# Multi-scale ReLU linear attention followed by non-local softmax attention

A Trainium2 kernel in raw Bass, and a series of changes to it. Each change is traced through the code, then its result is given.

The kernel is fully unrolled raw engine code for four images of 128 channels by 16 by 16 pixels, with one instruction stream per engine, and counting semaphores order all cross-engine work. The first layer projects K, Q and V on the tensor engine and runs ReLU linear attention once on the plain tokens. It runs it a second time on tokens made by a 5x5 depthwise plus grouped pointwise convolution, which is fed by planes stored to DRAM and reloaded as shifted slots. The second layer computes theta, phi and fused values per image, then a softmax with the row maximum subtracted, and adds the result to the residual. Eight PSUM banks named `bank[0]` to `bank[7]` are reused across phases, and gpsimd prepares borders, masks and part of the convolution weights.

## The inputs

The reference program's inputs, by name, type and shape:

~~~text
x: float32 [4, 128, 16, 16]
L0_conv_w_qkv: float32 [384, 128, 1, 1]
L0_conv_w_dw: float32 [384, 1, 5, 5]
L0_conv_w_pw: float32 [384, 8, 1, 1]
L0_conv_w_proj: float32 [128, 256, 1, 1]
L1_conv_W_theta: float32 [64, 128]
L1_conv_b_theta: float32 [64]
L1_conv_W_phi: float32 [64, 128]
L1_conv_b_phi: float32 [64]
L1_conv_W_fuse: float32 [128, 128]
L1_conv_b_fuse: float32 [128]
~~~

## The kernel

This version passes the check below.

~~~python
from contextlib import ExitStack
import numpy as np
import concourse.bass as bass
from concourse import mybir
F32 = mybir.dt.float32
ALU = mybir.AluOpType
ACT = mybir.ActivationFunctionType
AX_X = mybir.AxisListType.X
P = 128
B, C, H, W = 4, 128, 16, 16
N = H * W
E = 8
HEADS = 16
KINDS = 3
GROUPS = HEADS * KINDS
TAPS = 5
HP, WP = H // 2, W // 2
PR, PCOL = HP + 2, WP + 2
ROW = B * PCOL
PLANE = PR * ROW
WIN = 3
SLOT = HP * ROW
KROWS = WIN * 4 * E
NPIX = B * HP * WP
D = 64
EPS = 1e-15
Q, K, V = 0, 1, 2
ORDER = (K, Q, V)
CHUNKS = {K: (0, 1, 2, 3, 4), Q: (0, 2, 4), V: (0, 2, 4)}
TLEN = GROUPS * TAPS * TAPS
TPAD = TAPS + 1
TSPAN = TPAD + TLEN
TROW = TSPAN + TAPS * TAPS
TFILL = -(-2 * E * TROW // P)
def shape_constants():
    p = np.arange(P)[:, None]
    m = np.arange(P)[None, :]
    same0 = p % HEADS == m % HEADS
    same1 = p // E == m // E
    cross = p // E == m % HEADS
    gather = p == m % 32 // E * 32 + m // 32 * E + m % E
    pick0 = (p % 32 < HEADS) & (p % HEADS == m % HEADS)
    pick1 = (p % 2 == 0) & (p % 32 // 2 == m // E)
    u, py, px = p // 32, p // 16 % 2, p // 8 % 2
    valid = []
    for v in range(WIN):
        for aa, bb in ((0, 0), (0, 1), (1, 0), (1, 1)):
            dy = 2 * u + py - (1 - aa)
            dx = 2 * v + px - (1 - bb)
            valid.append((dy >= 0) & (dy < TAPS) & (dx >= 0) & (dx < TAPS))
    total = (p % E == m[:, :32] % E) & (p // 32 == m[:, :32] // E)
    parts = [same0, same1, pick0, pick1, cross, gather, total, *valid]
    return np.concatenate([np.asarray(a, np.float32) for a in parts], axis=1)
def conv_attention_kernel(nc, x, w_qkv, w_dw, w_pw, w_proj, w_theta, b_theta, w_phi, b_phi,
                          w_fuse, b_fuse, const_in, out):
    with ExitStack() as ctx:
        def sb(name, *shape):
            return ctx.enter_context(nc.sbuf_tensor(name, list(shape), F32))
        def sem(name):
            return ctx.enter_context(nc.semaphore(name))
        xs = sb("xs", P, B, N)
        wqkv_n = sb("wqkv_n", P, KINDS, C)
        wpw_n = sb("wpw_n", P, KINDS, E)
        wproj_n = sb("wproj_n", P, 2 * P)
        wfuse_n = sb("wfuse_n", P, C)
        wth_n = sb("wth_n", D, C)
        wph_n = sb("wph_n", D, C)
        bth = sb("bth", D, 1)
        bph = sb("bph", D, 1)
        bfu = sb("bfu", P, 1)
        bth_s = sb("bth_s", D, 1)
        ident = sb("ident", P, P)
        consts = sb("consts", P, 6 * P + 32 + 4 * WIN)
        same = [consts[:, 0:P], consts[:, P:2 * P]]
        pick = consts[:, 2 * P:4 * P].rearrange("p (a m) -> p a m", a=2)
        pick_b = sb("pick_b", P, B, 2, P)
        cross, gather = consts[:, 4 * P:5 * P], consts[:, 5 * P:6 * P]
        total = consts[:, 6 * P:6 * P + 32]
        valid = consts[0:KROWS, 6 * P + 32:6 * P + 32 + 4 * WIN]
        warm = sb("warm", P, N)
        wqkv_t = sb("wqkv_t", P, KINDS, P)
        wpw_r = sb("wpw_r", P, KINDS, WIN * 4, E)
        wpw_t = sb("wpw_t", KROWS, GROUPS * E)
        wproj_t = sb("wproj_t", P, 2, P)
        wfuse_t = sb("wfuse_t", P, C)
        wth_t = sb("wth_t", P, D)
        wph_t = sb("wph_t", P, D)
        taps = sb("taps", KROWS, TSPAN)
        wsel = sb("wsel", KROWS, GROUPS, 4 * WIN)
        wconv = sb("wconv", KROWS, KINDS, HEADS, 4 * WIN, E)
        planes = sb("planes", P, KINDS, 4, PLANE)
        slots = sb("slots", KROWS, KINDS, HEADS, SLOT)
        rq = [sb(f"rq{a}", P, B, N) for a in range(2)]
        kt0 = sb("kt0", P, B, 2, P)
        vt0 = sb("vt0", P, B, 2, P)
        conv = sb("conv", P, KINDS, 4, NPIX)
        kt1 = sb("kt1", P, 2, 4, P)
        vt1 = sb("vt1", P, 2, 4, P)
        vk = [sb(f"vk{a}", P, B, P) for a in range(2)]
        ks = [sb(f"ks{a}", P, B, 32) for a in range(2)]
        m2 = [sb(f"m2{a}", P, B, P) for a in range(2)]
        ksum0 = sb("ksum0", P, B)
        ksum1 = sb("ksum1", P, 4, B)
        k_copy = sb("k_copy", P, N)
        den = [sb(f"den{a}", P, N) for a in range(2)]
        rden = [sb(f"rden{a}", P, N) for a in range(2)]
        qs = [sb(f"qs{a}", P, B, N) for a in range(2)]
        x1 = sb("x1", P, B, N)
        theta = sb("theta", D, B, N)
        phi = sb("phi", D, B, N)
        gf = sb("gf", P, B, 2, C)
        nmx = sb("nmx", P, B, 2)
        rs = sb("rs", P, B, 2)
        rrs = sb("rrs", P, B, 2)
        kn, vn = qs[1], x1
        spare = planes[:, :, :, :].rearrange("p k a l -> p (k a l)")
        pr = spare[:, 0:2 * B * N].rearrange("p (b q n) -> p b q n", b=B, q=2)
        pt = spare[:, 2 * B * N:4 * B * N].rearrange("p (b k n) -> p b k n", b=B, k=2)
        pn = conv[:, :, :, :].rearrange("p k r n -> p (k r n)")[:, 0:2 * B * N].rearrange(
            "p (b q n) -> p b q n", b=B, q=2)
        ys = kt0[:, :, :, :].rearrange("p b t c -> p b (t c)")
        bank = [ctx.enter_context(nc.psum_tensor(f"bank{i}", [P, 512], F32)) for i in range(8)]
        taps_d = nc.dram_tensor("taps_d", [P * TFILL], F32, kind="Internal").ap()
        planes_d = [nc.dram_tensor(f"planes_d{k}", [4, P, PLANE], F32, kind="Internal").ap()
                    for k in range(KINDS)]
        ld_wqkv, ld_x, ld_const = sem("ld_wqkv"), sem("ld_x"), sem("ld_const")
        ld_wpw, ld_wproj, ld_wl1, ld_bias = sem("ld_wpw"), sem("ld_wproj"), sem("ld_wl1"), sem("ld_bias")
        taps_cleared, taps_in_dram, ld_taps = sem("taps_cleared"), sem("taps_in_dram"), sem("ld_taps")
        planes_in_dram = [sem(f"planes_in_dram{k}") for k in range(KINDS)]
        ld_slots = {(k, r): sem(f"ld_slots{k}{r}") for k in ORDER for r in CHUNKS[k][:-1]}
        stored = sem("stored")
        border_zero, warm_set, ident_set = sem("border_zero"), sem("warm_set"), sem("ident_set")
        pick_zero, pick_set = sem("pick_zero"), sem("pick_set")
        wconv_pool, wconv_dve, wsel_done = sem("wconv_pool"), sem("wconv_dve"), sem("wsel_done")
        wt_mm, wt_out = sem("wt_mm"), sem("wt_out")
        wpw_copied = sem("wpw_copied")
        wpw_mm, wpw_out = sem("wpw_mm"), sem("wpw_out")
        wpr_mm, wpr_out = sem("wpr_mm"), sem("wpr_out")
        wl1_mm, wl1_out = sem("wl1_mm"), sem("wl1_out")
        nat_mm, nat_act, nat_dve = sem("nat_mm"), sem("nat_act"), sem("nat_dve")
        rq0_act, rq0_dve = sem("rq0_act"), sem("rq0_dve")
        kn_act, kn_dve, vn_act, vn_dve = sem("kn_act"), sem("kn_dve"), sem("vn_act"), sem("vn_dve")
        kt0_mm, vt0_mm, kt0_out = sem("kt0_mm"), sem("vt0_mm"), sem("kt0_out")
        vt0_dve, vt0_act = sem("vt0_dve"), sem("vt0_act")
        vk_mm = [sem(f"vk_mm{a}") for a in range(2)]
        vk_out = [sem(f"vk_out{a}") for a in range(2)]
        den_mm = [sem(f"den_mm{a}") for a in range(2)]
        den_out = [sem(f"den_out{a}") for a in range(2)]
        rden_out = [sem(f"rden_out{a}") for a in range(2)]
        m2_mm = [sem(f"m2_mm{a}") for a in range(2)]
        m2_out = [sem(f"m2_out{a}") for a in range(2)]
        m2_last_out = sem("m2_last_out")
        bc_mm = [sem(f"bc_mm{a}") for a in range(2)]
        qs_out = [sem(f"qs_out{a}") for a in range(2)]
        conv_mm, conv_act, conv_dve = sem("conv_mm"), sem("conv_act"), sem("conv_dve")
        tr_k_mm, tr_v_mm, kt1_out = sem("tr_k_mm"), sem("tr_v_mm"), sem("kt1_out")
        vt1_act, vt1_dve = sem("vt1_act"), sem("vt1_dve")
        natq_mm, rq1_act, rq1_dve = sem("natq_mm"), sem("rq1_act"), sem("rq1_dve")
        proj_mm, x1_out, tot_mm = sem("proj_mm"), sem("x1_out"), sem("tot_mm")
        ks0_sum, ks1_sum, ks_out = sem("ks0_sum"), sem("ks1_sum"), [sem(f"ks_out{a}") for a in range(2)]
        tf_mm, tp_out, gf_out = sem("tf_mm"), sem("tp_out"), [sem(f"gf_out{b}") for b in range(B)]
        bias_scaled, f_mm, nmx_out, exp_out = sem("bias_scaled"), sem("f_mm"), sem("nmx_out"), sem("exp_out")
        rrs_out, pn_out = sem("rrs_out"), sem("pn_out")
        pt_mm, pt_out = sem("pt_mm"), [sem(f"pt_out{b}") for b in range(B)]
        y_mm, y_out = sem("y_mm"), sem("y_out")
        def parity(t, py, px, order="y b x"):
            v = t[:, :, :].rearrange(f"c b (y p x q) -> c p q {order}", p=2, q=2, y=HP, x=WP)
            return v[:, py, px]
        def split(i, order="y b x"):
            return bank[i][:, :].rearrange(f"c (q {order}) -> c q {order}", q=2, b=B, y=HP, x=WP)
        def conv_weights(kind, heads):
            sel = wsel[:, :, :].rearrange("p (h k) w -> p k h w", k=KINDS)[:, kind, heads]
            pw = wpw_t[:, :].rearrange("p (h k o) -> p k h o", k=KINDS, o=E)[:, kind, heads]
            shape = [KROWS, heads.stop - heads.start, 4 * WIN, E]
            return (wconv[:, kind, heads], sel.unsqueeze(3).broadcast_to(shape),
                    pw.unsqueeze(2).broadcast_to(shape))
        def plane_rows(kind, py):
            v = planes[:, kind, 2 * py:2 * py + 2, ROW:PLANE - ROW]
            return v.rearrange("c q (m x) -> c q m x", x=PCOL)[:, :, :, 1:1 + WP]
        def plane_bank(kind, py):
            return bank[NAT[kind][py]][:, :].rearrange("c (q m x) -> c q m x", q=2, x=WP)
        NAT = {K: (4, 5), Q: (0, 3), V: (6, 7)}
        CONV = {K: (0, 3), Q: (1, 2), V: (0, 3)}
        DEN, SUMS, TR = 5, (6, 7), {K: (5, 6), V: (4, 7)}
        SPREAD, VK, M2 = ((4, 7), (1, 2)), ((4, 4), (1, 2)), ((6, 7), (4, 7))
        NATQ = (4, 7)
        FIRST, SECOND = (0, 3, 5, 6), (1, 2, 4, 7)
        def conv_out(kind, half):
            return conv[:, kind, 2 * half:2 * half + 2, :].rearrange("p r n -> p (r n)")
        def tokens(t, pair):
            return t[:, 2 * pair:2 * pair + 2].rearrange("p b t c -> p (b t c)")
        def by_phase(t, pair):
            return t[:, pair].rearrange("p a (h e) -> p h a e", e=E)
        def unbordered(t, py):
            return t[:, :, :].rearrange("c b (p m x) -> c p m b x", p=2, x=WP)[:, py]
        def nat_bank(kind, py):
            return bank[NAT[kind][py]][:, :].rearrange("c (m b x) -> c m b x", b=B, x=WP)
        def v_by_token(pair):
            return (tokens(vt0, pair).rearrange("p (t h e) -> p t e h", e=E, h=HEADS),
                    bank[6 + pair][:, :].rearrange("p (t e h) -> p t e h", e=E, h=HEADS))
        def m2_half(a, pair):
            return (m2[a][:, 2 * pair:2 * pair + 2, :].rearrange("p b c -> p (b c)"), bank[M2[a][pair]][:, 0:2 * P])
        def tr_bank(i):
            return bank[i][:, :].rearrange("p (h a e) -> p h a e", a=4, e=E)
        block = ctx.enter_context(nc.Block())
        @block.sync
        def _(sp):
            sp.dma_start(wqkv_n[:, :, :], w_qkv.rearrange("(n p) c u v -> p n (c u v)", p=P)).then_inc(ld_wqkv, 16)
            sp.wait_ge(warm_set, 1)
            sp.dma_start(taps_d.rearrange("(p t) -> p t", p=P), warm[:, 0:TFILL]).then_inc(taps_cleared, 16)
            sp.dma_start(wpw_n[:, :, :], w_pw.rearrange("(n p) c u v -> p n (c u v)", p=P)).then_inc(ld_wpw, 16)
            sp.wait_ge(taps_cleared, 16)
            for px in range(2):
                rows = taps_d[px * E * TROW:(px + 1) * E * TROW].rearrange("(c t) -> c t", c=E)
                sp.dma_start(rows[:, TPAD - px:TPAD - px + TLEN].rearrange("c (g t) -> g c t", t=TAPS * TAPS),
                             w_dw.rearrange("(g c) o u v -> g c (o u v)", c=E)).then_inc(taps_in_dram, 16)
            def planes_out(i, py):
                sp.wait_ge((nat_act, nat_dve)[py], i + 1)
                a = slice(2 * py, 2 * py + 2)
                sp.dma_start(planes_d[ORDER[i]][a].rearrange("a p l -> p a l"),
                             planes[:, ORDER[i], a, :]).then_inc(planes_in_dram[ORDER[i]], 16)
            def slots_in(kind, n):
                first, end = CHUNKS[kind][n:n + 2]
                heads = slice(4 * first, 4 * end)
                sp.wait_ge(planes_in_dram[kind], 32)
                src = planes_d[kind].rearrange("a (c g) l -> (a c) g l", c=E)
                for u in range(WIN):
                    sp.dma_start(slots[32 * u:32 * (u + 1), kind, heads, :],
                                 src[:, heads, u * ROW:u * ROW + SLOT]).then_inc(ld_slots[kind, first], 16)
            sp.wait_ge(border_zero, 2)
            planes_out(0, 0)
            planes_out(0, 1)
            sp.wait_ge(taps_in_dram, 32)
            src = bass.AP(taps_d.tensor, taps_d.offset, [[TAPS, 2 * WIN], [TROW, 2 * E], [1, TSPAN]])
            sp.dma_start(taps[:, :], src).then_inc(ld_taps, 16)
            planes_out(1, 0)
            slots_in(K, 0)
            slots_in(K, 1)
            slots_in(K, 2)
            planes_out(1, 1)
            slots_in(K, 3)
            planes_out(2, 0)
            slots_in(Q, 0)
            planes_out(2, 1)
            slots_in(Q, 1)
            slots_in(V, 0)
            slots_in(V, 1)
            for b in range(B):
                sp.wait_ge(y_out, b + 1)
                sp.dma_start(out[b].rearrange("c h w -> c (h w)"), ys[:, b, :]).then_inc(stored, 16)
            sp.wait_ge(stored, 16 * B)
        @block.gpsimd
        def _(pool):
            nc.gpsimd.memset(ident[:, :], 0.0).then_inc(ident_set, 1)
            pool.wait_ge(ident_set, 1)
            nc.gpsimd.affine_select(out=ident[:, :], in_=ident[:, :], compare_op=ALU.not_equal, fill=1.0,
                                    base=0, pattern=[[-1, P]], channel_multiplier=1).then_inc(ident_set, 1)
            allp = planes[:, :, :, :].rearrange("c k a l -> c (k a) l")
            rows = allp.rearrange("c a (r l) -> c a r l", r=PR)
            nc.gpsimd.memset(rows[:, :, 0:PR:PR - 1, :], 0.0).then_inc(border_zero, 1)
            cols = allp[:, :, ROW:PLANE - ROW].rearrange("c a (m x) -> c a m x", x=PCOL)
            nc.gpsimd.memset(cols[:, :, :, 0:PCOL:PCOL - 1], 0.0).then_inc(border_zero, 1)
            pool.dma_start(consts[:, :], const_in).then_inc(ld_const, 16)
            nc.gpsimd.memset(pick_b[:, :, :, :], 0.0).then_inc(pick_zero, 1)
            pool.dma_start(bth[:, :], b_theta.rearrange("(p o) -> p o", o=1)).then_inc(ld_bias, 16)
            pool.dma_start(bph[:, :], b_phi.rearrange("(p o) -> p o", o=1)).then_inc(ld_bias, 16)
            pool.dma_start(bfu[:, :], b_fuse.rearrange("(p o) -> p o", o=1)).then_inc(ld_bias, 16)
            pool.wait_ge(ld_const, 16)
            pool.wait_ge(ld_taps, 16)
            for aa in range(2):
                at = TAPS * aa
                src = taps[:, at:at + TLEN].rearrange("p (g t) -> p g t", t=TAPS * TAPS)[:, :, 0:2 * WIN]
                src = src.rearrange("p g (v b) -> p g v b", b=2)
                m = valid.rearrange("p (v a b) -> p a v b", a=2, b=2)[:, aa].unsqueeze(1).broadcast_to([KROWS, GROUPS, WIN, 2])
                dst = wsel[:, :, :].rearrange("p g (v a b) -> p a g v b", a=2, b=2)[:, aa]
                nc.gpsimd.tensor_tensor(dst, src, m, ALU.mult).then_inc(wsel_done, 1)
            pool.wait_ge(pick_zero, 1)
            for b in range(B):
                rows = slice(32 * b, 32 * (b + 1))
                if b:
                    pool.wait_ge(pick_set, b)
                nc.gpsimd.tensor_copy(pick_b[rows, b], pick[rows]).then_inc(pick_set, 1)
            pool.wait_ge(pick_set, B)
            pool.wait_ge(wsel_done, 2)
            pool.wait_ge(wpw_out, 1)
            for kind in (Q, V):
                nc.gpsimd.tensor_tensor(*conv_weights(kind, slice(0, HEADS)), ALU.mult).then_inc(wconv_pool, 1)
        @block.scalar
        def _(act):
            act.dma_start(xs[:, :, :], x.rearrange("b c h w -> c b (h w)")).then_inc(ld_x, 16)
            act.dma_start(wproj_n[:, :], w_proj.rearrange("o c u v -> o (c u v)")).then_inc(ld_wproj, 16)
            act.dma_start(wfuse_n[:, :], w_fuse).then_inc(ld_wl1, 16)
            act.dma_start(wth_n[:, :], w_theta).then_inc(ld_wl1, 16)
            act.dma_start(wph_n[:, :], w_phi).then_inc(ld_wl1, 16)
            act.wait_ge(ld_wpw, 16)
            nc.scalar.activation(wpw_r[:, :, :, :], wpw_n[:, :, :].unsqueeze(2).broadcast_to([P, KINDS, WIN * 4, E]),
                                 ACT.Copy).then_inc(wpw_copied, 1)
            def plain_key_sums(images):
                act.wait_ge(kn_act, 1)
                act.wait_ge(kn_dve, 1)
                for b in images:
                    if b:
                        act.wait_ge(ks0_sum, b)
                    nc.scalar.activation(k_copy[:, :], kn[:, b, :], ACT.Copy, accum_out=ksum0[:, b:b + 1]).then_inc(ks0_sum, 1)
            for i, kind in enumerate(ORDER):
                act.wait_ge(nat_mm, 2 * i + 1)
                nc.scalar.activation(plane_rows(kind, 0), plane_bank(kind, 0), ACT.Copy).then_inc(nat_act, 1)
                if kind == K:
                    nc.scalar.activation(unbordered(kn, 0), nat_bank(K, 0), ACT.Relu).then_inc(kn_act, 1)
                if kind == Q:
                    for px in range(2):
                        nc.scalar.activation(parity(rq[0], 0, px), split(NAT[Q][0])[:, px], ACT.Relu).then_inc(rq0_act, 1)
                    plain_key_sums((0, 1))
                if kind == V:
                    nc.scalar.activation(unbordered(vn, 0), nat_bank(V, 0), ACT.Copy).then_inc(vn_act, 1)
                    plain_key_sums((2, 3))
            for pair in range(2):
                act.wait_ge(kt0_mm, pair + 1)
                nc.scalar.activation(tokens(kt0, pair), bank[4 + pair][:, :], ACT.Copy).then_inc(kt0_out, 1)
            act.wait_ge(vt0_mm, 2)
            nc.scalar.activation(*v_by_token(1), ACT.Copy).then_inc(vt0_act, 1)
            act.wait_ge(wpr_mm, 1)
            nc.scalar.activation(wproj_t[:, :, :].rearrange("p a c -> p (a c)"), bank[1][:, 0:2 * P], ACT.Copy).then_inc(wpr_out, 1)
            act.wait_ge(wl1_mm, 1)
            nc.scalar.activation(wfuse_t[:, :], bank[2][:, 0:C], ACT.Copy).then_inc(wl1_out, 1)
            nc.scalar.activation(wth_t[:, :], bank[2][:, C:C + D], ACT.Copy).then_inc(wl1_out, 1)
            nc.scalar.activation(wph_t[:, :], bank[2][:, C + D:C + 2 * D], ACT.Copy).then_inc(wl1_out, 1)
            for pair in range(2):
                act.wait_ge(m2_mm[0], pair + 1)
                nc.scalar.activation(*m2_half(0, pair), ACT.Copy).then_inc(m2_out[0], 1)
            for i, kind in enumerate(ORDER):
                act.wait_ge(conv_mm, 2 * i + 1)
                nc.scalar.activation(conv_out(kind, 0), bank[CONV[kind][0]][:, :],
                                     ACT.Relu if kind == K else ACT.Copy).then_inc(conv_act, 1)
                if kind == Q:
                    for pair in range(2):
                        act.wait_ge(tr_k_mm, pair + 1)
                        nc.scalar.activation(by_phase(kt1, pair), tr_bank(TR[K][pair]), ACT.Copy).then_inc(kt1_out, 1)
                    act.wait_ge(natq_mm, 1)
                    for bb in range(2):
                        nc.scalar.activation(parity(rq[1], 1, 1 - bb, "b y x"), split(NATQ[0], "b y x")[:, bb],
                                             ACT.Relu).then_inc(rq1_act, 1)
            act.wait_ge(tr_v_mm, 1)
            nc.scalar.activation(by_phase(vt1, 0), tr_bank(TR[V][0]), ACT.Copy).then_inc(vt1_act, 1)
            act.wait_ge(m2_mm[1], 1)
            nc.scalar.activation(*m2_half(1, 0), ACT.Copy).then_inc(m2_out[1], 1)
            act.wait_ge(ld_bias, 48)
            act.wait_ge(bias_scaled, 1)
            def theta_phi(b):
                act.wait_ge(tf_mm, b + 1)
                src = bank[SECOND[b]]
                nc.scalar.activation(theta[:, b, :], src[0:D, 0:N], ACT.Identity, bias=bth_s[:, 0:1],
                                     scale=D ** -0.5).then_inc(tp_out, 1)
                nc.scalar.activation(phi[:, b, :], src[D:2 * D, 0:N], ACT.Identity, bias=bph[:, 0:1]).then_inc(tp_out, 1)
            def values(b):
                act.wait_ge(tf_mm, b + 1)
                nc.scalar.activation(gf[:, b].rearrange("p k c -> p (k c)"), bank[SECOND[b]][:, N:2 * N],
                                     ACT.Copy).then_inc(gf_out[b], 1)
            def exponentials(b):
                act.wait_ge(nmx_out, b + 1)
                for qc in range(2):
                    nc.scalar.activation(pr[:, b, qc, :], bank[FIRST[b]][:, qc * N:(qc + 1) * N], ACT.Exp,
                                         bias=nmx[:, b, qc:qc + 1],
                                         accum_out=rs[:, b, qc:qc + 1]).then_inc(exp_out, 1)
            def transposed(b):
                act.wait_ge(pt_mm, b + 1)
                nc.scalar.activation(pt[:, b].rearrange("p k n -> p (k n)"), bank[SECOND[b]][:, :], ACT.Copy).then_inc(pt_out[b], 1)
            for step, b in ((theta_phi, 0), (values, 0), (theta_phi, 1), (theta_phi, 2), (exponentials, 0),
                            (theta_phi, 3), (exponentials, 1), (exponentials, 2), (transposed, 0), (values, 2),
                            (exponentials, 3), (values, 3), (transposed, 2), (transposed, 3)):
                step(b)
        @block.vector
        def _(dve):
            nc.vector.memset(warm[:, :], 0.0).then_inc(warm_set, 1)
            dve.wait_ge(wt_mm, 1)
            src = bank[1][:, 0:KINDS * P].rearrange("c (h k e) -> c k e h", k=KINDS, e=E)
            for kind in ORDER:
                nc.vector.tensor_copy(wqkv_t[:, kind].rearrange("c (e h) -> c e h", e=E), src[:, kind]).then_inc(wt_out, 1)
            for i, kind in enumerate(ORDER):
                dve.wait_ge(nat_mm, 2 * i + 2)
                nc.vector.tensor_copy(plane_rows(kind, 1), plane_bank(kind, 1)).then_inc(nat_dve, 1)
                if kind == K:
                    nc.vector.tensor_scalar_max(unbordered(kn, 1), nat_bank(K, 1), 0.0).then_inc(kn_dve, 1)
                if kind == Q:
                    for px in range(2):
                        nc.vector.tensor_scalar_max(parity(rq[0], 1, px), split(NAT[Q][1])[:, px], 0.0).then_inc(rq0_dve, 1)
                    dve.wait_ge(wpw_mm, 1)
                    nc.vector.tensor_copy(wpw_t[:, :], bank[2][0:KROWS, 0:GROUPS * E]).then_inc(wpw_out, 1)
                if kind == V:
                    nc.vector.tensor_copy(unbordered(vn, 1), nat_bank(V, 1)).then_inc(vn_dve, 1)
            def key_sums(a, sums):
                shape = [P, B, 2, HEADS] if a == 0 else [P, B, HEADS, 2]
                if a == 0:
                    mask = same[0][:, 0:32].rearrange("p (t h) -> p t h", t=2)
                    dst = ks[0][:, :, :].rearrange("p b (t h) -> p b t h", t=2)
                else:
                    mask = same[1].rearrange("p (h e) -> p h e", e=E)[:, :, 0:2]
                    dst = ks[1][:, :, :].rearrange("p b (h t) -> p b h t", t=2)
                nc.vector.tensor_tensor(dst, sums.unsqueeze(2).unsqueeze(3).broadcast_to(shape),
                                        mask.unsqueeze(1).broadcast_to(shape), ALU.mult).then_inc(ks_out[a], 1)
            dve.wait_ge(ld_const, 16)
            dve.wait_ge(ks0_sum, B)
            key_sums(0, ksum0[:, :])
            dve.wait_ge(vt0_mm, 1)
            nc.vector.tensor_copy(*v_by_token(0)).then_inc(vt0_dve, 1)
            dve.wait_ge(wsel_done, 2)
            dve.wait_ge(wpw_out, 1)
            nc.vector.tensor_tensor(*conv_weights(K, slice(0, 8)), ALU.mult).then_inc(wconv_dve, 1)
            def attend_sums(a, n):
                dve.wait_ge(vk_mm[a], n + 1)
                if a == 0:
                    shape = [P, B * E, HEADS // 4, 4]
                    for b in range(B):
                        src = bank[VK[0][0]][:, 32 * b:32 * (b + 1)].rearrange("p (e m) -> p e m", m=4)
                        shape = [P, E, HEADS // 4, 4]
                        nc.vector.tensor_tensor(vk[0][:, b, :].rearrange("p (e j m) -> p e j m", j=HEADS // 4, m=4),
                                                src.unsqueeze(2).broadcast_to(shape),
                                                cross.rearrange("p (e j m) -> p e j m", j=HEADS // 4, m=4),
                                                ALU.mult).then_inc(vk_out[0], 1)
                else:
                    shape = [P, 2, HEADS // 4, 32]
                    src = bank[VK[1][n]][:, 0:64].rearrange("p (b m) -> p b m", m=32)
                    nc.vector.tensor_tensor(vk[1][:, n::2, :].rearrange("p b (j m) -> p b j m", m=32),
                                            src.unsqueeze(2).broadcast_to(shape),
                                            same[1].rearrange("p (j m) -> p j m", m=32).unsqueeze(1).broadcast_to(shape),
                                            ALU.mult).then_inc(vk_out[1], 1)
            def reciprocals(a):
                dve.wait_ge(den_mm[a], 1)
                nc.vector.tensor_scalar_add(den[a][:, :], bank[DEN][:, 0:N], EPS).then_inc(den_out[a], 1)
                dve.wait_ge(den_out[a], 1)
                nc.vector.reciprocal(rden[a][:, :], den[a][:, :]).then_inc(rden_out[a], 1)
            def scale_q(a, pair):
                dve.wait_ge(bc_mm[a], pair + 1)
                o = qs[a][:, 2 * pair:2 * pair + 2, :].rearrange("p b n -> p (b n)")
                q = rq[a][:, 2 * pair:2 * pair + 2, :].rearrange("p b n -> p (b n)")
                nc.vector.tensor_tensor(o, bank[SPREAD[a][pair]][:, :], q, ALU.mult).then_inc(qs_out[a], 1)
            def conv_last_rounds(i):
                kind = ORDER[i]
                dve.wait_ge(conv_mm, 2 * i + 2)
                if kind == K:
                    nc.vector.tensor_scalar_max(conv_out(kind, 1), bank[CONV[kind][1]][:, :], 0.0).then_inc(conv_dve, 1)
                else:
                    nc.vector.tensor_copy(conv_out(kind, 1), bank[CONV[kind][1]][:, :]).then_inc(conv_dve, 1)
            reciprocals(0)
            attend_sums(0, 0)
            nc.vector.tensor_tensor(*conv_weights(K, slice(8, HEADS)), ALU.mult).then_inc(wconv_dve, 1)
            conv_last_rounds(0)
            for half in range(2):
                dve.wait_ge((conv_act, conv_dve)[half], 1)
                src = conv[:, K, 2 * half:2 * half + 2, :].rearrange("p r (b n) -> p r b n", b=B)
                nc.vector.tensor_reduce(ksum1[:, 2 * half:2 * half + 2, :], src, AX_X, ALU.add).then_inc(ks1_sum, 1)
            scale_q(0, 0)
            scale_q(0, 1)
            conv_last_rounds(1)
            dve.wait_ge(tot_mm, 1)
            key_sums(1, bank[6][:, 0:B])
            dve.wait_ge(natq_mm, 2)
            for bb in range(2):
                nc.vector.tensor_scalar_max(parity(rq[1], 0, 1 - bb, "b y x"), split(NATQ[1], "b y x")[:, bb],
                                            0.0).then_inc(rq1_dve, 1)
            reciprocals(1)
            conv_last_rounds(2)
            scale_q(1, 0)
            scale_q(1, 1)
            dve.wait_ge(tr_v_mm, 2)
            nc.vector.tensor_copy(by_phase(vt1, 1), tr_bank(TR[V][1])).then_inc(vt1_dve, 1)
            attend_sums(1, 0)
            attend_sums(1, 1)
            dve.wait_ge(m2_mm[1], 2)
            nc.vector.tensor_copy(*m2_half(1, 1)).then_inc(m2_last_out, 1)
            def first_layer(b):
                dve.wait_ge(proj_mm, b + 1)
                nc.vector.tensor_tensor(x1[:, b, :], bank[FIRST[b]][:, 0:N], xs[:, b, :], ALU.add).then_inc(x1_out, 1)
            def maxima(b):
                dve.wait_ge(f_mm, b + 1)
                nc.vector.tensor_reduce(nmx[:, b, :], bank[FIRST[b]][:, :].rearrange("p (q n) -> p q n", q=2),
                                        AX_X, ALU.max, negate=True).then_inc(nmx_out, 1)
            def values(b):
                dve.wait_ge(tp_out, 2 * b + 2)
                nc.vector.tensor_copy(gf[:, b].rearrange("p k c -> p (k c)"),
                                      bank[SECOND[b]][:, N:2 * N]).then_inc(gf_out[b], 1)
            def normalize(b):
                dve.wait_ge(exp_out, 2 * b + 2)
                nc.vector.reciprocal(rrs[:, b, :], rs[:, b, :]).then_inc(rrs_out, 1)
                dve.wait_ge(rrs_out, b + 1)
                for qc in range(2):
                    nc.vector.tensor_scalar_mul(pn[:, b, qc, :], pr[:, b, qc, :], rrs[:, b, qc:qc + 1]).then_inc(pn_out, 1)
            def transposed(b):
                dve.wait_ge(pt_mm, b + 1)
                nc.vector.tensor_copy(pt[:, b].rearrange("p k n -> p (k n)"), bank[SECOND[b]][:, :]).then_inc(pt_out[b], 1)
            def result(b):
                dve.wait_ge(y_mm, b + 1)
                nc.vector.scalar_tensor_tensor(ys[:, b, :], bank[FIRST[b]][:, 0:N], bfu[:, 0:1], x1[:, b, :],
                                               ALU.add, ALU.add).then_inc(y_out, 1)
            dve.wait_ge(ld_bias, 48)
            nc.vector.tensor_scalar_mul(bth_s[:, :], bth[:, :], D ** -0.5).then_inc(bias_scaled, 1)
            for step, b in ((first_layer, 0), (first_layer, 1), (first_layer, 2), (first_layer, 3), (maxima, 0),
                            (maxima, 1), (normalize, 0), (maxima, 2), (values, 1), (normalize, 1), (maxima, 3),
                            (normalize, 2), (transposed, 1), (normalize, 3), (result, 0), (result, 1),
                            (result, 2), (result, 3)):
                step(b)
        @block.tensor
        def _(pe):
            pe.wait_ge(warm_set, 1)
            def keep_warm(n):
                for _ in range(n):
                    nc.tensor.matmul(bank[3][:, 0:N], warm[:, 0:P], warm[:, :], start=True, stop=True)
            keep_warm(2)
            pe.wait_ge(ld_wqkv, 16)
            pe.wait_ge(ident_set, 2)
            for n in range(KINDS):
                last = nc.tensor.transpose(bank[1][:, n * P:(n + 1) * P], wqkv_n[:, n, :], ident[:, :])
            last.then_inc(wt_mm, 1)
            keep_warm(1)
            pe.wait_ge(ld_x, 16)
            def natural(i):
                kind = ORDER[i]
                pe.wait_ge(wt_out, i + 1)
                for py in range(2):
                    for px in range(2):
                        last = nc.tensor.matmul(bank[NAT[kind][py]][:, px * NPIX:(px + 1) * NPIX],
                                                wqkv_t[:, kind, :], parity(xs, py, px), start=True, stop=True)
                    last.then_inc(nat_mm, 1)
            natural(0)
            natural(1)
            pe.wait_ge(wpw_copied, 1)
            for n in range(KINDS):
                src = wpw_r[:, n].rearrange("p s e -> p (s e)")
                last = nc.tensor.transpose(bank[2][0:KROWS, n * P:(n + 1) * P], src, ident[:, :])
            last.then_inc(wpw_mm, 1)
            natural(2)
            pe.wait_ge(ld_wproj, 16)
            nc.tensor.transpose(bank[1][:, 0:P], wproj_n[:, 0:P], ident[:, :])
            nc.tensor.transpose(bank[1][:, P:2 * P], wproj_n[:, P:2 * P], ident[:, :]).then_inc(wpr_mm, 1)
            def plain_tokens(t, banks, done):
                for pair in range(2):
                    for n in range(4):
                        b, py = 2 * pair + n // 2, n % 2
                        last = nc.tensor.transpose(bank[banks[pair]][:, n * P:(n + 1) * P],
                                                   t[:, b, py * P:(py + 1) * P], ident[:, :])
                    last.then_inc(done, 1)
            pe.wait_ge(kn_act, 1)
            pe.wait_ge(kn_dve, 1)
            plain_tokens(kn, (4, 5), kt0_mm)
            pe.wait_ge(ld_wl1, 48)
            pe.wait_ge(wpw_out, 1)
            nc.tensor.transpose(bank[2][:, 0:C], wfuse_n[:, :], ident[:, :])
            nc.tensor.transpose(bank[2][:, C:C + D], wth_n[:, :], ident[0:D, 0:D])
            nc.tensor.transpose(bank[2][:, C + D:C + 2 * D], wph_n[:, :], ident[0:D, 0:D]).then_inc(wl1_mm, 1)
            pe.wait_ge(vn_act, 1)
            pe.wait_ge(vn_dve, 1)
            plain_tokens(vn, (6, 7), vt0_mm)
            def denominators(a):
                pe.wait_ge(ks_out[a], 1)
                pe.wait_ge((rq0_act, rq1_act)[a], 2)
                pe.wait_ge((rq0_dve, rq1_dve)[a], 2)
                for b in range(B):
                    last = nc.tensor.matmul(bank[DEN][32 * b:32 * (b + 1), 0:N], ks[a][:, b, :], rq[a][:, b, :],
                                            start=True, stop=True)
                last.then_inc(den_mm[a], 1)
            def projected_sums(a):
                pe.wait_ge(vk_out[a], (B, 2)[a])
                for pair in range(2):
                    for s in range(2):
                        last = nc.tensor.matmul(bank[M2[a][pair]][:, s * P:(s + 1) * P], vk[a][:, 2 * pair + s, :],
                                                wproj_t[:, a, :], start=True, stop=True)
                    last.then_inc(m2_mm[a], 1)
            def spread(a, pair):
                pe.wait_ge(rden_out[a], 1)
                pe.wait_ge(pick_set, B)
                for s in range(2):
                    b = 2 * pair + s
                    last = nc.tensor.matmul(bank[SPREAD[a][pair]][:, s * N:(s + 1) * N], pick_b[:, b, a, :], rden[a][:, :],
                                            start=True, stop=True)
                last.then_inc(bc_mm[a], 1)
            def convolve(i, r):
                kind = ORDER[i]
                if (kind, r) in ld_slots:
                    pe.wait_ge(ld_slots[kind, r], 16 * WIN)
                dst = bank[CONV[kind][r // 2]]
                at = r % 2 * NPIX
                for v in range(WIN):
                    for j in range(4):
                        h = 4 * r + j
                        w = wconv[:, kind, h, 4 * v:4 * (v + 1), :].rearrange("p a o -> p (a o)")
                        src = slots[:, kind, h, :].rearrange("p (y b x) -> p b y x", b=B, x=PCOL)[:, :, :, v:v + WP]
                        last = nc.tensor.matmul(dst[32 * j:32 * (j + 1), at:at + NPIX], w, src,
                                                start=v == 0, stop=v == WIN - 1)
                if r % 2:
                    last.then_inc(conv_mm, 1)
            def by_token(kind, pair, done):
                for r in range(4):
                    src = conv[:, kind, r, pair * P:(pair + 1) * P]
                    last = nc.tensor.transpose(bank[TR[kind][pair]][:, r * P:(r + 1) * P], src, ident[:, :])
                last.then_inc(done, 1)
            pe.wait_ge(kt0_out, 2)
            denominators(0)
            pe.wait_ge(vt0_dve, 1)
            pe.wait_ge(vt0_act, 1)
            for b in range(B):
                for t in range(2):
                    for j in range(4):
                        k4 = kt0[:, b, t, :].rearrange("p (e h) -> p e h", e=E)[:, :, 4 * j:4 * j + 4]
                        dst = bank[VK[0][0]][32 * j:32 * (j + 1), 32 * b:32 * (b + 1)]
                        last = nc.tensor.matmul(dst, vt0[:, b, t, 32 * j:32 * (j + 1)], k4, start=t == 0, stop=t == 1)
            last.then_inc(vk_mm[0], 1)
            pe.wait_ge(wconv_dve, 1)
            convolve(0, 0)
            convolve(0, 1)
            pe.wait_ge(wpr_out, 1)
            projected_sums(0)
            pe.wait_ge(wconv_dve, 2)
            convolve(0, 2)
            convolve(0, 3)
            spread(0, 0)
            pe.wait_ge(m2_out[0], 2)
            spread(0, 1)
            pe.wait_ge(wconv_pool, 1)
            convolve(1, 0)
            convolve(1, 1)
            pe.wait_ge(conv_act, 1)
            pe.wait_ge(conv_dve, 1)
            by_token(K, 0, tr_k_mm)
            by_token(K, 1, tr_k_mm)
            pe.wait_ge(wl1_out, 3)
            convolve(1, 2)
            convolve(1, 3)
            pe.wait_ge(wconv_pool, 2)
            convolve(2, 0)
            pe.wait_ge(kt1_out, 2)
            pe.wait_ge(ks1_sum, 2)
            for r in range(4):
                last = nc.tensor.matmul(bank[6][32 * r:32 * (r + 1), 0:B], total, ksum1[:, r, :], start=True, stop=True)
            last.then_inc(tot_mm, 1)
            pe.wait_ge(conv_act, 2)
            pe.wait_ge(conv_dve, 2)
            pe.wait_ge(qs_out[0], 2)
            for aa in range(2):
                for bb in range(2):
                    w = gather[:, 32 * (2 * aa + bb):32 * (2 * aa + bb + 1)]
                    for r in range(4):
                        last = nc.tensor.matmul(bank[NATQ[aa]][32 * r:32 * (r + 1), bb * NPIX:(bb + 1) * NPIX], w,
                                                conv[:, Q, r, :], start=True, stop=True)
                last.then_inc(natq_mm, 1)
            convolve(2, 1)
            denominators(1)
            convolve(2, 2)
            convolve(2, 3)
            spread(1, 0)
            spread(1, 1)
            pe.wait_ge(conv_act, 3)
            pe.wait_ge(conv_dve, 3)
            by_token(V, 0, tr_v_mm)
            by_token(V, 1, tr_v_mm)
            def project(b, a):
                if a == 0:
                    pe.wait_ge(den_out[1], 1)
                    pe.wait_ge(ks_out[1], 1)
                else:
                    pe.wait_ge((m2_out[1], m2_last_out)[b // 2], 1)
                    pe.wait_ge(qs_out[1], b // 2 + 1)
                last = nc.tensor.matmul(bank[FIRST[b]][:, 0:N], m2[a][:, b, :], qs[a][:, b, :],
                                        start=a == 0, stop=a == 1)
                if a == 1:
                    last.then_inc(proj_mm, 1)
            def theta_phi_values(b):
                pe.wait_ge(x1_out, b + 1)
                dst = bank[SECOND[b]]
                nc.tensor.matmul(dst[0:D, 0:N], wth_t[:, :], x1[:, b, :], start=True, stop=True)
                nc.tensor.matmul(dst[D:2 * D, 0:N], wph_t[:, :], x1[:, b, :], start=True, stop=True)
                for kc in range(2):
                    last = nc.tensor.matmul(dst[:, N + kc * C:N + (kc + 1) * C], x1[:, b, kc * P:(kc + 1) * P],
                                            wfuse_t[:, :], start=True, stop=True)
                last.then_inc(tf_mm, 1)
            def scores(b):
                pe.wait_ge(tp_out, 2 * b + 2)
                for qc in range(2):
                    last = nc.tensor.matmul(bank[FIRST[b]][:, qc * N:(qc + 1) * N], theta[:, b, qc * P:(qc + 1) * P],
                                            phi[:, b, :], start=True, stop=True)
                last.then_inc(f_mm, 1)
            def transpose_probs(b):
                pe.wait_ge(pn_out, 2 * b + 2)
                pe.wait_ge(gf_out[b], 1)
                for kc in range(2):
                    for qc in range(2):
                        at = kc * N + qc * P
                        last = nc.tensor.transpose(bank[SECOND[b]][:, at:at + P], pn[:, b, qc, kc * P:(kc + 1) * P], ident[:, :])
                last.then_inc(pt_mm, 1)
            def attend(b):
                pe.wait_ge(pt_out[b], 1)
                for kc in range(2):
                    last = nc.tensor.matmul(bank[FIRST[b]][:, 0:N], gf[:, b, kc, :], pt[:, b, kc, :],
                                            start=kc == 0, stop=kc == 1)
                last.then_inc(y_mm, 1)
            project(0, 0)
            project(1, 0)
            pe.wait_ge(vt1_act, 1)
            pe.wait_ge(vt1_dve, 1)
            for s in range(2):
                pe.wait_ge(qs_out[1], s + 1)
                rows = slice(D * s, D * (s + 1))
                for pair in range(2):
                    for ph in range(4):
                        for j in range(4):
                            cols = slice(32 * j, 32 * (j + 1))
                            last = nc.tensor.matmul(bank[VK[1][s]][cols, 32 * pair:32 * (pair + 1)], vt1[rows, pair, ph, cols],
                                                    kt1[rows, pair, ph, cols], start=ph == 0, stop=ph == 3)
                last.then_inc(vk_mm[1], 1)
            project(2, 0)
            projected_sums(1)
            project(3, 0)
            for b in range(B):
                project(b, 1)
            for step, b in ((theta_phi_values, 0), (theta_phi_values, 1), (theta_phi_values, 2), (scores, 0),
                            (scores, 1), (theta_phi_values, 3), (scores, 2), (scores, 3), (transpose_probs, 0),
                            (transpose_probs, 1), (attend, 0), (transpose_probs, 2), (attend, 1),
                            (transpose_probs, 3), (attend, 2), (attend, 3)):
                step(b)
_INS = ["x", "L0_conv_w_qkv", "L0_conv_w_dw", "L0_conv_w_pw", "L0_conv_w_proj", "L1_conv_W_theta",
        "L1_conv_b_theta", "L1_conv_W_phi", "L1_conv_b_phi", "L1_conv_W_fuse", "L1_conv_b_fuse"]
def kernel(**inputs):
    import concourse.bacc as bacc
    from concourse.bass_utils import run_bass_kernel_spmd
    nc = bacc.Bacc("TRN2", target_bir_lowering=False, num_devices=1)
    arrays = {n: np.ascontiguousarray(inputs[n]) for n in _INS}
    arrays["shape_constants"] = shape_constants()
    args, in_map = [], {}
    for name, a in arrays.items():
        in_map[f"in_{name}"] = a
        args.append(nc.dram_tensor(f"in_{name}", a.shape, mybir.dt.from_np(a.dtype), kind="ExternalInput").ap())
    out = nc.dram_tensor("out_0", (B, C, H, W), F32, kind="ExternalOutput").ap()
    conv_attention_kernel(nc, *args, out)
    r = run_bass_kernel_spmd(nc, [in_map], core_ids=[0])
    return r.results[0]["out_0"]
~~~

## The check

Each version is built for the chip and then run in the instruction-level simulator with its race detector on. The run must end, and the outputs must be finite and agree with the reference within bounds. A version can fail by a data race (a PSUM bank conflict among them), a semaphore race, a deadlock, NaN or inf, wrong values, a read of memory that it has not written, or a refusal by the build. The simulator fills memory that was never written with NaN and refuses most reads of bytes that still belong to an earlier tile.

## Change 1, to the kernel above

~~~diff
--- before.py
+++ after.py
@@ -158,7 +158,7 @@
         natq_mm, rq1_act, rq1_dve = sem("natq_mm"), sem("rq1_act"), sem("rq1_dve")
         proj_mm, x1_out, tot_mm = sem("proj_mm"), sem("x1_out"), sem("tot_mm")
         ks0_sum, ks1_sum, ks_out = sem("ks0_sum"), sem("ks1_sum"), [sem(f"ks_out{a}") for a in range(2)]
-        tf_mm, tp_out, gf_out = sem("tf_mm"), sem("tp_out"), [sem(f"gf_out{b}") for b in range(B)]
+        tf_mm, tp_out, gf_out = sem("tf_mm"), sem("tp_out"), sem("gf_out")
         bias_scaled, f_mm, nmx_out, exp_out = sem("bias_scaled"), sem("f_mm"), sem("nmx_out"), sem("exp_out")
         rrs_out, pn_out = sem("rrs_out"), sem("pn_out")
         pt_mm, pt_out = sem("pt_mm"), [sem(f"pt_out{b}") for b in range(B)]
@@ -239,10 +239,10 @@
             slots_in(K, 2)
             planes_out(1, 1)
             slots_in(K, 3)
+            slots_in(Q, 0)
             planes_out(2, 0)
-            slots_in(Q, 0)
+            slots_in(Q, 1)
             planes_out(2, 1)
-            slots_in(Q, 1)
             slots_in(V, 0)
             slots_in(V, 1)
             for b in range(B):
@@ -353,9 +353,8 @@
                                      scale=D ** -0.5).then_inc(tp_out, 1)
                 nc.scalar.activation(phi[:, b, :], src[D:2 * D, 0:N], ACT.Identity, bias=bph[:, 0:1]).then_inc(tp_out, 1)
             def values(b):
-                act.wait_ge(tf_mm, b + 1)
                 nc.scalar.activation(gf[:, b].rearrange("p k c -> p (k c)"), bank[SECOND[b]][:, N:2 * N],
-                                     ACT.Copy).then_inc(gf_out[b], 1)
+                                     ACT.Copy).then_inc(gf_out, 1)
             def exponentials(b):
                 act.wait_ge(nmx_out, b + 1)
                 for qc in range(2):
@@ -365,9 +364,9 @@
             def transposed(b):
                 act.wait_ge(pt_mm, b + 1)
                 nc.scalar.activation(pt[:, b].rearrange("p k n -> p (k n)"), bank[SECOND[b]][:, :], ACT.Copy).then_inc(pt_out[b], 1)
-            for step, b in ((theta_phi, 0), (values, 0), (theta_phi, 1), (theta_phi, 2), (exponentials, 0),
-                            (theta_phi, 3), (exponentials, 1), (exponentials, 2), (transposed, 0), (values, 2),
-                            (exponentials, 3), (values, 3), (transposed, 2), (transposed, 3)):
+            for step, b in ((theta_phi, 0), (values, 0), (theta_phi, 1), (values, 1), (exponentials, 0), (theta_phi, 2),
+                            (values, 2), (exponentials, 1), (theta_phi, 3), (values, 3), (exponentials, 2), (transposed, 1),
+                            (exponentials, 3), (transposed, 3)):
                 step(b)
         @block.vector
         def _(dve):
@@ -475,10 +474,6 @@
                 dve.wait_ge(f_mm, b + 1)
                 nc.vector.tensor_reduce(nmx[:, b, :], bank[FIRST[b]][:, :].rearrange("p (q n) -> p q n", q=2),
                                         AX_X, ALU.max, negate=True).then_inc(nmx_out, 1)
-            def values(b):
-                dve.wait_ge(tp_out, 2 * b + 2)
-                nc.vector.tensor_copy(gf[:, b].rearrange("p k c -> p (k c)"),
-                                      bank[SECOND[b]][:, N:2 * N]).then_inc(gf_out[b], 1)
             def normalize(b):
                 dve.wait_ge(exp_out, 2 * b + 2)
                 nc.vector.reciprocal(rrs[:, b, :], rs[:, b, :]).then_inc(rrs_out, 1)
@@ -495,9 +490,9 @@
             dve.wait_ge(ld_bias, 48)
             nc.vector.tensor_scalar_mul(bth_s[:, :], bth[:, :], D ** -0.5).then_inc(bias_scaled, 1)
             for step, b in ((first_layer, 0), (first_layer, 1), (first_layer, 2), (first_layer, 3), (maxima, 0),
-                            (maxima, 1), (normalize, 0), (maxima, 2), (values, 1), (normalize, 1), (maxima, 3),
-                            (normalize, 2), (transposed, 1), (normalize, 3), (result, 0), (result, 1),
-                            (result, 2), (result, 3)):
+                            (normalize, 0), (maxima, 1), (maxima, 2), (transposed, 0), (normalize, 1), (maxima, 3),
+                            (normalize, 2), (result, 0), (transposed, 2), (normalize, 3),
+                            (result, 1), (result, 2), (result, 3)):
                 step(b)
         @block.tensor
         def _(pe):
@@ -511,7 +506,6 @@
             for n in range(KINDS):
                 last = nc.tensor.transpose(bank[1][:, n * P:(n + 1) * P], wqkv_n[:, n, :], ident[:, :])
             last.then_inc(wt_mm, 1)
-            keep_warm(1)
             pe.wait_ge(ld_x, 16)
             def natural(i):
                 kind = ORDER[i]
@@ -680,7 +674,7 @@
                 last.then_inc(f_mm, 1)
             def transpose_probs(b):
                 pe.wait_ge(pn_out, 2 * b + 2)
-                pe.wait_ge(gf_out[b], 1)
+                pe.wait_ge(gf_out, b + 1)
                 for kc in range(2):
                     for qc in range(2):
                         at = kc * N + qc * P
@@ -707,12 +701,12 @@
                                                     kt1[rows, pair, ph, cols], start=ph == 0, stop=ph == 3)
                 last.then_inc(vk_mm[1], 1)
             project(2, 0)
+            project(3, 0)
             projected_sums(1)
-            project(3, 0)
             for b in range(B):
                 project(b, 1)
             for step, b in ((theta_phi_values, 0), (theta_phi_values, 1), (theta_phi_values, 2), (scores, 0),
-                            (scores, 1), (theta_phi_values, 3), (scores, 2), (scores, 3), (transpose_probs, 0),
+                            (theta_phi_values, 3), (scores, 1), (scores, 2), (transpose_probs, 0), (scores, 3),
                             (transpose_probs, 1), (attend, 0), (transpose_probs, 2), (attend, 1),
                             (transpose_probs, 3), (attend, 2), (attend, 3)):
                 step(b)
~~~

The change merges the `gf_out` semaphores into one, runs every `values` step on the scalar engine without its own `tf_mm` wait, drops one `keep_warm` matmul, and reorders DMA, attention and projection steps. Two things are to be checked: whether `gf_out` at `b + 1` guarantees that `bank[SECOND[b]]` is free for `transpose_probs(b)`, and whether the new step orders on the three engines contain no circular wait.

`gf_out` now has one producer, `values(b)` on the scalar engine, with one increment per call in the order 0, 1, 2, 3. The Trainium skill's page "PSUM — Partial Sum Buffer" gives that queue as strict FIFO, so count `b + 1` belongs to `values(b)`. Both activations of `theta_phi(b)`, which read columns `0:N`, stand ahead of it, and their `act.wait_ge(tf_mm, b + 1)` covers `values(b)` too. When `pe.wait_ge(gf_out, b + 1)` passes, both halves of `bank[SECOND[b]]` have been read.

`exponentials(0)` needs `maxima(0)`, hence `scores(0)`, hence `tp_out` at 2. `maxima(1)` follows `normalize(0)`, which needs `exp_out` at 2; its `scores(1)` needs `tp_out` at 4, reached before `exponentials(0)`. `scores(2)` and `scores(3)` need `theta_phi(2)` and `theta_phi(3)`, both ahead of `exponentials(2)`. `transposed(1)` needs `normalize(1)`, hence `exponentials(1)`, which is ahead of it; `transposed(2)` follows `normalize(2)`. Each wait points at a step whose own predecessors are met. `project(3, 0)` writes `bank[6]` and `projected_sums(1)` writes banks 4 and 7, so their swap shares nothing. On the sync engine `slots_in(Q, 0)` still follows both Q stores, `planes_out(1, 0)` and `planes_out(1, 1)`.

Verdict: it passes the check.

Result: the version passed the check.

## Change 2, on top of change 1

~~~diff
--- before.py
+++ after.py
@@ -24,9 +24,10 @@
 NPIX = B * HP * WP
 D = 64
 EPS = 1e-15
+WARM = 2
 Q, K, V = 0, 1, 2
 ORDER = (K, Q, V)
-CHUNKS = {K: (0, 1, 2, 3, 4), Q: (0, 2, 4), V: (0, 2, 4)}
+CHUNKS = {K: (0, 1, 2, 4), Q: (0, 2, 4), V: (0, 2, 4)}
 TLEN = GROUPS * TAPS * TAPS
 TPAD = TAPS + 1
 TSPAN = TPAD + TLEN
@@ -214,35 +215,31 @@
                 rows = taps_d[px * E * TROW:(px + 1) * E * TROW].rearrange("(c t) -> c t", c=E)
                 sp.dma_start(rows[:, TPAD - px:TPAD - px + TLEN].rearrange("c (g t) -> g c t", t=TAPS * TAPS),
                              w_dw.rearrange("(g c) o u v -> g c (o u v)", c=E)).then_inc(taps_in_dram, 16)
-            def planes_out(i, py):
-                sp.wait_ge((nat_act, nat_dve)[py], i + 1)
-                a = slice(2 * py, 2 * py + 2)
-                sp.dma_start(planes_d[ORDER[i]][a].rearrange("a p l -> p a l"),
-                             planes[:, ORDER[i], a, :]).then_inc(planes_in_dram[ORDER[i]], 16)
+            sp.wait_ge(taps_in_dram, 32)
+            src = bass.AP(taps_d.tensor, taps_d.offset, [[TAPS, 2 * WIN], [TROW, 2 * E], [1, TSPAN]])
+            sp.dma_start(taps[:, :], src).then_inc(ld_taps, 16)
+            def planes_out(i):
+                sp.wait_ge(nat_act, i + 1)
+                sp.wait_ge(nat_dve, i + 1)
+                sp.dma_start(planes_d[ORDER[i]].rearrange("a p l -> p a l"),
+                             planes[:, ORDER[i], :, :]).then_inc(planes_in_dram[ORDER[i]], 16)
             def slots_in(kind, n):
                 first, end = CHUNKS[kind][n:n + 2]
                 heads = slice(4 * first, 4 * end)
-                sp.wait_ge(planes_in_dram[kind], 32)
+                sp.wait_ge(planes_in_dram[kind], 16)
                 src = planes_d[kind].rearrange("a (c g) l -> (a c) g l", c=E)
                 for u in range(WIN):
                     sp.dma_start(slots[32 * u:32 * (u + 1), kind, heads, :],
                                  src[:, heads, u * ROW:u * ROW + SLOT]).then_inc(ld_slots[kind, first], 16)
             sp.wait_ge(border_zero, 2)
-            planes_out(0, 0)
-            planes_out(0, 1)
-            sp.wait_ge(taps_in_dram, 32)
-            src = bass.AP(taps_d.tensor, taps_d.offset, [[TAPS, 2 * WIN], [TROW, 2 * E], [1, TSPAN]])
-            sp.dma_start(taps[:, :], src).then_inc(ld_taps, 16)
-            planes_out(1, 0)
+            planes_out(0)
+            planes_out(1)
             slots_in(K, 0)
             slots_in(K, 1)
             slots_in(K, 2)
-            planes_out(1, 1)
-            slots_in(K, 3)
             slots_in(Q, 0)
-            planes_out(2, 0)
+            planes_out(2)
             slots_in(Q, 1)
-            planes_out(2, 1)
             slots_in(V, 0)
             slots_in(V, 1)
             for b in range(B):
@@ -274,13 +271,13 @@
                 m = valid.rearrange("p (v a b) -> p a v b", a=2, b=2)[:, aa].unsqueeze(1).broadcast_to([KROWS, GROUPS, WIN, 2])
                 dst = wsel[:, :, :].rearrange("p g (v a b) -> p a g v b", a=2, b=2)[:, aa]
                 nc.gpsimd.tensor_tensor(dst, src, m, ALU.mult).then_inc(wsel_done, 1)
+            pool.wait_ge(pick_set, B)
             pool.wait_ge(pick_zero, 1)
             for b in range(B):
                 rows = slice(32 * b, 32 * (b + 1))
                 if b:
                     pool.wait_ge(pick_set, b)
                 nc.gpsimd.tensor_copy(pick_b[rows, b], pick[rows]).then_inc(pick_set, 1)
-            pool.wait_ge(pick_set, B)
             pool.wait_ge(wsel_done, 2)
             pool.wait_ge(wpw_out, 1)
             for kind in (Q, V):
@@ -364,8 +361,8 @@
             def transposed(b):
                 act.wait_ge(pt_mm, b + 1)
                 nc.scalar.activation(pt[:, b].rearrange("p k n -> p (k n)"), bank[SECOND[b]][:, :], ACT.Copy).then_inc(pt_out[b], 1)
-            for step, b in ((theta_phi, 0), (values, 0), (theta_phi, 1), (values, 1), (exponentials, 0), (theta_phi, 2),
-                            (values, 2), (exponentials, 1), (theta_phi, 3), (values, 3), (exponentials, 2), (transposed, 1),
+            for step, b in ((theta_phi, 0), (values, 0), (theta_phi, 1), (values, 1), (theta_phi, 2), (exponentials, 0),
+                            (values, 2), (theta_phi, 3), (exponentials, 1), (values, 3), (exponentials, 2), (transposed, 1),
                             (exponentials, 3), (transposed, 3)):
                 step(b)
         @block.vector
@@ -397,11 +394,8 @@
                     dst = ks[1][:, :, :].rearrange("p b (h t) -> p b h t", t=2)
                 nc.vector.tensor_tensor(dst, sums.unsqueeze(2).unsqueeze(3).broadcast_to(shape),
                                         mask.unsqueeze(1).broadcast_to(shape), ALU.mult).then_inc(ks_out[a], 1)
-            dve.wait_ge(ld_const, 16)
             dve.wait_ge(ks0_sum, B)
             key_sums(0, ksum0[:, :])
-            dve.wait_ge(vt0_mm, 1)
-            nc.vector.tensor_copy(*v_by_token(0)).then_inc(vt0_dve, 1)
             dve.wait_ge(wsel_done, 2)
             dve.wait_ge(wpw_out, 1)
             nc.vector.tensor_tensor(*conv_weights(K, slice(0, 8)), ALU.mult).then_inc(wconv_dve, 1)
@@ -440,6 +434,8 @@
                     nc.vector.tensor_scalar_max(conv_out(kind, 1), bank[CONV[kind][1]][:, :], 0.0).then_inc(conv_dve, 1)
                 else:
                     nc.vector.tensor_copy(conv_out(kind, 1), bank[CONV[kind][1]][:, :]).then_inc(conv_dve, 1)
+            dve.wait_ge(vt0_mm, 1)
+            nc.vector.tensor_copy(*v_by_token(0)).then_inc(vt0_dve, 1)
             reciprocals(0)
             attend_sums(0, 0)
             nc.vector.tensor_tensor(*conv_weights(K, slice(8, HEADS)), ALU.mult).then_inc(wconv_dve, 1)
@@ -490,17 +486,15 @@
             dve.wait_ge(ld_bias, 48)
             nc.vector.tensor_scalar_mul(bth_s[:, :], bth[:, :], D ** -0.5).then_inc(bias_scaled, 1)
             for step, b in ((first_layer, 0), (first_layer, 1), (first_layer, 2), (first_layer, 3), (maxima, 0),
-                            (normalize, 0), (maxima, 1), (maxima, 2), (transposed, 0), (normalize, 1), (maxima, 3),
+                            (maxima, 1), (normalize, 0), (maxima, 2), (transposed, 0), (normalize, 1), (maxima, 3),
                             (normalize, 2), (result, 0), (transposed, 2), (normalize, 3),
                             (result, 1), (result, 2), (result, 3)):
                 step(b)
         @block.tensor
         def _(pe):
             pe.wait_ge(warm_set, 1)
-            def keep_warm(n):
-                for _ in range(n):
-                    nc.tensor.matmul(bank[3][:, 0:N], warm[:, 0:P], warm[:, :], start=True, stop=True)
-            keep_warm(2)
+            for _ in range(WARM):
+                nc.tensor.matmul(bank[3][:, 0:N], warm[:, 0:P], warm[:, :], start=True, stop=True)
             pe.wait_ge(ld_wqkv, 16)
             pe.wait_ge(ident_set, 2)
             for n in range(KINDS):
~~~

The change merges each kind's plane stores into one DMA, regroups the K slot loads, moves the `taps` load, the `vt0` copy and the `pick_set` wait, drops a vector-engine `ld_const` wait, and reorders late steps. Two things are to be checked: whether the mask in `consts` has landed when `key_sums(0, ...)` reads it, and whether each gpsimd wait on `pick_set` can be met where it stands.

`key_sums(0, ksum0[:, :])` takes its `mask` from `same[0]`, which is `consts[:, 0:P]`. The writer is gpsimd's `pool.dma_start(consts[:, :], const_in).then_inc(ld_const, 16)`. Ahead of the read the vector engine has waited on `wt_mm`, `nat_mm`, `wpw_mm` and `ks0_sum` at 4. None of those passes through `ld_const`: the tensor engine's only gpsimd wait so far is `ident_set`, raised before that DMA is issued, and the scalar key sums wait on `kn_act` and `kn_dve`. The first ordered wait is `dve.wait_ge(wsel_done, 2)`, which stands after `key_sums(0, ...)`. The multiply can read `consts` while the DMA is still writing it: a data race.

The second place is also faulty. `pool.wait_ge(pick_set, B)` needs 4, but the only four increments come from the copies below it, so gpsimd parks at 0. Nothing leading to `key_sums(0, ...)` waits on `pick_set`. The vector engine therefore reaches the unordered read while engines still advance, before the stall can stop them all.

Verdict: it fails with a data race.

Result: the version failed with a data race.

~~~text
RaceCondition: Single-core race (core 0)
READ(consts) without proper synchronization with prior op WRITE(consts) that updates ld_const to 16, but this READ only waited on ld_const >= 0. The prior op is SDMA packets on SWDGE queue 0 (qPoolDynamic) engines 0,1,2,3,4,5,6,7,8,9,10,11,12,13,14,15 (#0 on engine 0).
Prior Instruction I-117 :  PL DMACopy out=[dt.float32@consts_set:[[812, 128], [1, 812]]] in=[dt.float32@in_shape_constants_set:[[812, 128], [1, 812]]] queue=qPoolDynamic mode=Copy oob_is_err=True cce_op=AluOpType.bypass single_packet=False ant_dge_precooked=False  update:S[ld_const]+=16
[cut]
~~~

## Change 3, on top of change 1

~~~diff
--- before.py
+++ after.py
@@ -24,9 +24,10 @@
 NPIX = B * HP * WP
 D = 64
 EPS = 1e-15
+WARM = 2
 Q, K, V = 0, 1, 2
 ORDER = (K, Q, V)
-CHUNKS = {K: (0, 1, 2, 3, 4), Q: (0, 2, 4), V: (0, 2, 4)}
+CHUNKS = {K: (0, 1, 2, 4), Q: (0, 2, 4), V: (0, 2, 4)}
 TLEN = GROUPS * TAPS * TAPS
 TPAD = TAPS + 1
 TSPAN = TPAD + TLEN
@@ -214,35 +215,31 @@
                 rows = taps_d[px * E * TROW:(px + 1) * E * TROW].rearrange("(c t) -> c t", c=E)
                 sp.dma_start(rows[:, TPAD - px:TPAD - px + TLEN].rearrange("c (g t) -> g c t", t=TAPS * TAPS),
                              w_dw.rearrange("(g c) o u v -> g c (o u v)", c=E)).then_inc(taps_in_dram, 16)
-            def planes_out(i, py):
-                sp.wait_ge((nat_act, nat_dve)[py], i + 1)
-                a = slice(2 * py, 2 * py + 2)
-                sp.dma_start(planes_d[ORDER[i]][a].rearrange("a p l -> p a l"),
-                             planes[:, ORDER[i], a, :]).then_inc(planes_in_dram[ORDER[i]], 16)
+            sp.wait_ge(taps_in_dram, 32)
+            src = bass.AP(taps_d.tensor, taps_d.offset, [[TAPS, 2 * WIN], [TROW, 2 * E], [1, TSPAN]])
+            sp.dma_start(taps[:, :], src).then_inc(ld_taps, 16)
+            def planes_out(i):
+                sp.wait_ge(nat_act, i + 1)
+                sp.wait_ge(nat_dve, i + 1)
+                sp.dma_start(planes_d[ORDER[i]].rearrange("a p l -> p a l"),
+                             planes[:, ORDER[i], :, :]).then_inc(planes_in_dram[ORDER[i]], 16)
             def slots_in(kind, n):
                 first, end = CHUNKS[kind][n:n + 2]
                 heads = slice(4 * first, 4 * end)
-                sp.wait_ge(planes_in_dram[kind], 32)
+                sp.wait_ge(planes_in_dram[kind], 16)
                 src = planes_d[kind].rearrange("a (c g) l -> (a c) g l", c=E)
                 for u in range(WIN):
                     sp.dma_start(slots[32 * u:32 * (u + 1), kind, heads, :],
                                  src[:, heads, u * ROW:u * ROW + SLOT]).then_inc(ld_slots[kind, first], 16)
             sp.wait_ge(border_zero, 2)
-            planes_out(0, 0)
-            planes_out(0, 1)
-            sp.wait_ge(taps_in_dram, 32)
-            src = bass.AP(taps_d.tensor, taps_d.offset, [[TAPS, 2 * WIN], [TROW, 2 * E], [1, TSPAN]])
-            sp.dma_start(taps[:, :], src).then_inc(ld_taps, 16)
-            planes_out(1, 0)
+            planes_out(0)
+            planes_out(1)
             slots_in(K, 0)
             slots_in(K, 1)
             slots_in(K, 2)
-            planes_out(1, 1)
-            slots_in(K, 3)
             slots_in(Q, 0)
-            planes_out(2, 0)
+            planes_out(2)
             slots_in(Q, 1)
-            planes_out(2, 1)
             slots_in(V, 0)
             slots_in(V, 1)
             for b in range(B):
@@ -280,7 +277,6 @@
                 if b:
                     pool.wait_ge(pick_set, b)
                 nc.gpsimd.tensor_copy(pick_b[rows, b], pick[rows]).then_inc(pick_set, 1)
-            pool.wait_ge(pick_set, B)
             pool.wait_ge(wsel_done, 2)
             pool.wait_ge(wpw_out, 1)
             for kind in (Q, V):
@@ -364,8 +360,8 @@
             def transposed(b):
                 act.wait_ge(pt_mm, b + 1)
                 nc.scalar.activation(pt[:, b].rearrange("p k n -> p (k n)"), bank[SECOND[b]][:, :], ACT.Copy).then_inc(pt_out[b], 1)
-            for step, b in ((theta_phi, 0), (values, 0), (theta_phi, 1), (values, 1), (exponentials, 0), (theta_phi, 2),
-                            (values, 2), (exponentials, 1), (theta_phi, 3), (values, 3), (exponentials, 2), (transposed, 1),
+            for step, b in ((theta_phi, 0), (values, 0), (theta_phi, 1), (values, 1), (theta_phi, 2), (exponentials, 0),
+                            (values, 2), (theta_phi, 3), (exponentials, 1), (values, 3), (exponentials, 2), (transposed, 1),
                             (exponentials, 3), (transposed, 3)):
                 step(b)
         @block.vector
@@ -400,8 +396,6 @@
             dve.wait_ge(ld_const, 16)
             dve.wait_ge(ks0_sum, B)
             key_sums(0, ksum0[:, :])
-            dve.wait_ge(vt0_mm, 1)
-            nc.vector.tensor_copy(*v_by_token(0)).then_inc(vt0_dve, 1)
             dve.wait_ge(wsel_done, 2)
             dve.wait_ge(wpw_out, 1)
             nc.vector.tensor_tensor(*conv_weights(K, slice(0, 8)), ALU.mult).then_inc(wconv_dve, 1)
@@ -440,6 +434,8 @@
                     nc.vector.tensor_scalar_max(conv_out(kind, 1), bank[CONV[kind][1]][:, :], 0.0).then_inc(conv_dve, 1)
                 else:
                     nc.vector.tensor_copy(conv_out(kind, 1), bank[CONV[kind][1]][:, :]).then_inc(conv_dve, 1)
+            dve.wait_ge(vt0_mm, 1)
+            nc.vector.tensor_copy(*v_by_token(0)).then_inc(vt0_dve, 1)
             reciprocals(0)
             attend_sums(0, 0)
             nc.vector.tensor_tensor(*conv_weights(K, slice(8, HEADS)), ALU.mult).then_inc(wconv_dve, 1)
@@ -490,17 +486,15 @@
             dve.wait_ge(ld_bias, 48)
             nc.vector.tensor_scalar_mul(bth_s[:, :], bth[:, :], D ** -0.5).then_inc(bias_scaled, 1)
             for step, b in ((first_layer, 0), (first_layer, 1), (first_layer, 2), (first_layer, 3), (maxima, 0),
-                            (normalize, 0), (maxima, 1), (maxima, 2), (transposed, 0), (normalize, 1), (maxima, 3),
+                            (maxima, 1), (normalize, 0), (maxima, 2), (transposed, 0), (normalize, 1), (maxima, 3),
                             (normalize, 2), (result, 0), (transposed, 2), (normalize, 3),
                             (result, 1), (result, 2), (result, 3)):
                 step(b)
         @block.tensor
         def _(pe):
             pe.wait_ge(warm_set, 1)
-            def keep_warm(n):
-                for _ in range(n):
-                    nc.tensor.matmul(bank[3][:, 0:N], warm[:, 0:P], warm[:, :], start=True, stop=True)
-            keep_warm(2)
+            for _ in range(WARM):
+                nc.tensor.matmul(bank[3][:, 0:N], warm[:, 0:P], warm[:, :], start=True, stop=True)
             pe.wait_ge(ld_wqkv, 16)
             pe.wait_ge(ident_set, 2)
             for n in range(KINDS):
~~~

The change stores each kind's planes with one DMA, regroups the K slot loads, issues the `taps` load earlier, moves the vector engine's `vt0` copy, drops a gpsimd `pick_set` wait, and reorders late steps. Two things are to be checked: whether `planes_in_dram[kind]` at 16 covers all four planes that `slots_in` reads, and whether every reader of `pick_b` waits for all its writes.

`planes_out(i)` waits for `nat_act` and `nat_dve` at `i + 1`; the scalar engine writes planes 0 and 1 of that kind, the vector engine planes 2 and 3, and `border_zero` at 2 covers the borders. One DMA then stores all four planes and adds 16. The Trainium skill's page "DMA: Bandwidth & Descriptors" says the full 16 means all data landed, and each `planes_in_dram[kind]` has only this DMA, so 16 covers every plane `slots_in` reads. K's third chunk now loads heads 8 to 15 with three DMAs on `ld_slots[K, 2]`; `convolve(0, 2)` waits for 48, and `convolve(0, 3)` follows it.

`pick_b` is written by the memset, awaited through `pick_zero`, and by four copies that raise `pick_set` to 4. Its only reader, `spread`, holds `pe.wait_ge(pick_set, B)`. The dropped wait stood on gpsimd, whose remaining multiplies use partitions 0 to 95 of `wsel`, `wpw_t` and `wconv`. Copies 0 to 2 are complete before copy 3 issues, and copy 3 uses partitions 96 to 127, so nothing overlaps. The moved `vt0` copy now stands behind waits on `wsel_done` and `wpw_out`, which do not depend on it, and each reordered late step still waits only for steps that do not need it.

Verdict: it passes the check.

Result: the version passed the check.
